# Feed-forward stage: last pair of tiles peeled out of each engine's loop so that nothing is prefetched past the end, and a deeper staging ring for weight rounding

A Trainium2 kernel in raw Bass, reviewed for correctness before it was run.

## The reference

~~~python
import numpy as np
import jax
import jax.numpy as jnp
def _softmax(x, axis=-1):
    return jax.nn.softmax(x, axis=axis)
def _gelu(x):
    return jax.nn.gelu(x, approximate=True)
def _silu(x):
    return jax.nn.silu(x)
def _sigmoid(x):
    return jax.nn.sigmoid(x)
def _layernorm(x, axis=-1, eps=1e-05):
    m = jnp.mean(x, axis=axis, keepdims=True)
    v = jnp.var(x, axis=axis, keepdims=True)
    return (x - m) / jnp.sqrt(v + eps)
def _scatter_add(tgt, idx, src, axis=0):
    return tgt.at[idx].add(src)
def _segment_sum(src, seg, n):
    return jax.ops.segment_sum(src, seg, n)
kernel_name = 'mk_seq_postln_d1_jaxref_r4_5918de'
def setup_inputs(seed: int=0):
    np.random.seed(seed)
    _w = jnp.asarray
    def _L0_attn_setup():
        import jax, jax.numpy as jnp
        import numpy as np
        def _mamba_fwd(hidden_states, in_proj_w, conv_w, conv_b, x_proj_w, dt_proj_w, dt_proj_b, A_log, D_param, out_proj_w):
            Bsz, L, _ = hidden_states.shape
            d_inner = conv_w.shape[0]
            n = A_log.shape[1]
            r = dt_proj_w.shape[1]
            xz = jnp.einsum('bld,ed->ble', hidden_states, in_proj_w)
            x, z = (xz[..., :d_inner], xz[..., d_inner:])
            x_bdl = jnp.transpose(x, (0, 2, 1))
            kern = conv_w[:, None, :]
            xc = jax.lax.conv_general_dilated(x_bdl, kern, window_strides=(1,), padding=[(conv_w.shape[1] - 1, 0)], dimension_numbers=('NCH', 'OIH', 'NCH'), feature_group_count=d_inner)
            xc = xc + conv_b[None, :, None]
            xc = xc * jax.nn.sigmoid(xc)
            u = jnp.transpose(xc, (0, 2, 1))
            x_dbl = jnp.einsum('bld,ed->ble', u, x_proj_w)
            dt_lo = x_dbl[..., :r]
            B_ssm = x_dbl[..., r:r + n]
            C_ssm = x_dbl[..., r + n:]
            delta = jax.nn.softplus(jnp.einsum('blr,dr->bld', dt_lo, dt_proj_w) + dt_proj_b)
            A = -jnp.exp(A_log)
            def step(h, inp):
                d_t, u_t, b_t, c_t = inp
                dA = jnp.exp(d_t[..., None] * A)
                h = dA * h + (d_t * u_t)[..., None] * b_t[:, None, :]
                y_t = jnp.einsum('bdn,bn->bd', h, c_t)
                return (h, y_t)
            h0 = jnp.zeros((Bsz, d_inner, n), dtype=u.dtype)
            xs = (jnp.transpose(delta, (1, 0, 2)), jnp.transpose(u, (1, 0, 2)), jnp.transpose(B_ssm, (1, 0, 2)), jnp.transpose(C_ssm, (1, 0, 2)))
            _, ys = jax.lax.scan(step, h0, xs)
            y = jnp.transpose(ys, (1, 0, 2)) + u * D_param
            y = y * (z * jax.nn.sigmoid(z))
            return jnp.einsum('bld,ed->ble', y, out_proj_w)
        key = jax.random.key(seed)
        ks = jax.random.split(key, 10)
        B, L, D_MODEL = (2, 512, 256)
        D_INNER, N, W, R = (512, 16, 4, 64)
        s = 0.02
        return {'hidden_states': jax.random.normal(ks[0], (B, L, D_MODEL), jnp.float32), 'in_proj_w': jax.random.normal(ks[1], (2 * D_INNER, D_MODEL), jnp.float32) * s, 'conv_w': jax.random.normal(ks[2], (D_INNER, W), jnp.float32) * 0.2, 'conv_b': jax.random.normal(ks[3], (D_INNER,), jnp.float32) * 0.02, 'x_proj_w': jax.random.normal(ks[4], (R + 2 * N, D_INNER), jnp.float32) * s, 'dt_proj_w': jax.random.normal(ks[5], (D_INNER, R), jnp.float32) * R ** (-0.5), 'dt_proj_b': jnp.log(jnp.expm1(jnp.exp(jax.random.uniform(ks[6], (D_INNER,), jnp.float32, np.log(0.001), np.log(0.1)))) + 1e-20), 'A_log': jnp.log(jnp.broadcast_to(jnp.arange(1, N + 1, dtype=jnp.float32), (D_INNER, N))), 'D_param': jnp.ones((D_INNER,), jnp.float32), 'out_proj_w': jax.random.normal(ks[7], (D_MODEL, D_INNER), jnp.float32) * s}
    _L0_attn_in = _L0_attn_setup()
    def _L0_ffn_setup():
        import jax, jax.numpy as jnp
        import numpy as np
        D_IN, D_HID = (256, 1024)
        def _ternary(key, shape):
            return jax.random.randint(key, shape, -1, 2).astype(jnp.float32)
        def _tlin(x, w, s):
            return jnp.einsum('bsi,oi->bso', x, w) * s
        key = jax.random.key(seed)
        ks = jax.random.split(key, 12)
        inv = lambda fan: 1.0 / np.sqrt(fan).astype(np.float32)
        return {'x': jax.random.normal(ks[0], (4, 512, D_IN), dtype=jnp.float32), 'w1_w': _ternary(ks[1], (D_HID, D_IN)), 'w1_s': jax.random.uniform(ks[2], (D_HID,), dtype=jnp.float32) * inv(D_IN), 'w2_w': _ternary(ks[3], (D_HID, D_IN)), 'w2_s': jax.random.uniform(ks[4], (D_HID,), dtype=jnp.float32) * inv(D_IN), 'h1_w': _ternary(ks[5], (D_HID, D_HID)), 'h1_s': jax.random.uniform(ks[6], (D_HID,), dtype=jnp.float32) * inv(D_HID), 'h2_w': _ternary(ks[7], (D_HID, D_HID)), 'h2_s': jax.random.uniform(ks[8], (D_HID,), dtype=jnp.float32) * inv(D_HID), 'w3_w': _ternary(ks[9], (D_IN, D_HID)), 'w3_s': jax.random.uniform(ks[10], (D_IN,), dtype=jnp.float32) * inv(D_HID)}
    _L0_ffn_in = _L0_ffn_setup()
    _d = {'L0_attn_hidden_states': _L0_attn_in['hidden_states'], 'L0_attn_in_proj_w': _L0_attn_in['in_proj_w'], 'L0_attn_conv_w': _L0_attn_in['conv_w'], 'L0_attn_conv_b': _L0_attn_in['conv_b'], 'L0_attn_x_proj_w': _L0_attn_in['x_proj_w'], 'L0_attn_dt_proj_w': _L0_attn_in['dt_proj_w'], 'L0_attn_dt_proj_b': _L0_attn_in['dt_proj_b'], 'L0_attn_A_log': _L0_attn_in['A_log'], 'L0_attn_D_param': _L0_attn_in['D_param'], 'L0_attn_out_proj_w': _L0_attn_in['out_proj_w'], 'L0_ffn_w1_w': _L0_ffn_in['w1_w'], 'L0_ffn_w1_s': _L0_ffn_in['w1_s'], 'L0_ffn_w2_w': _L0_ffn_in['w2_w'], 'L0_ffn_w2_s': _L0_ffn_in['w2_s'], 'L0_ffn_h1_w': _L0_ffn_in['h1_w'], 'L0_ffn_h1_s': _L0_ffn_in['h1_s'], 'L0_ffn_h2_w': _L0_ffn_in['h2_w'], 'L0_ffn_h2_s': _L0_ffn_in['h2_s'], 'L0_ffn_w3_w': _L0_ffn_in['w3_w'], 'L0_ffn_w3_s': _L0_ffn_in['w3_s']}
    _x0 = _d['L0_attn_hidden_states']
    _d['L0_attn_hidden_states'] = jax.random.normal(jax.random.fold_in(jax.random.key(seed), 1), (4, 2048, 256), dtype=_x0.dtype)
    del _x0
    return _d
def reference(L0_attn_hidden_states, L0_attn_in_proj_w, L0_attn_conv_w, L0_attn_conv_b, L0_attn_x_proj_w, L0_attn_dt_proj_w, L0_attn_dt_proj_b, L0_attn_A_log, L0_attn_D_param, L0_attn_out_proj_w, L0_ffn_w1_w, L0_ffn_w1_s, L0_ffn_w2_w, L0_ffn_w2_s, L0_ffn_h1_w, L0_ffn_h1_s, L0_ffn_h2_w, L0_ffn_h2_s, L0_ffn_w3_w, L0_ffn_w3_s):
    def _L0_attn_ref(hidden_states, in_proj_w, conv_w, conv_b, x_proj_w, dt_proj_w, dt_proj_b, A_log, D_param, out_proj_w):
        import jax, jax.numpy as jnp
        import numpy as np
        def _mamba_fwd(hidden_states, in_proj_w, conv_w, conv_b, x_proj_w, dt_proj_w, dt_proj_b, A_log, D_param, out_proj_w):
            Bsz, L, _ = hidden_states.shape
            d_inner = conv_w.shape[0]
            n = A_log.shape[1]
            r = dt_proj_w.shape[1]
            xz = jnp.einsum('bld,ed->ble', hidden_states, in_proj_w)
            x, z = (xz[..., :d_inner], xz[..., d_inner:])
            x_bdl = jnp.transpose(x, (0, 2, 1))
            kern = conv_w[:, None, :]
            xc = jax.lax.conv_general_dilated(x_bdl, kern, window_strides=(1,), padding=[(conv_w.shape[1] - 1, 0)], dimension_numbers=('NCH', 'OIH', 'NCH'), feature_group_count=d_inner)
            xc = xc + conv_b[None, :, None]
            xc = xc * jax.nn.sigmoid(xc)
            u = jnp.transpose(xc, (0, 2, 1))
            x_dbl = jnp.einsum('bld,ed->ble', u, x_proj_w)
            dt_lo = x_dbl[..., :r]
            B_ssm = x_dbl[..., r:r + n]
            C_ssm = x_dbl[..., r + n:]
            delta = jax.nn.softplus(jnp.einsum('blr,dr->bld', dt_lo, dt_proj_w) + dt_proj_b)
            A = -jnp.exp(A_log)
            def step(h, inp):
                d_t, u_t, b_t, c_t = inp
                dA = jnp.exp(d_t[..., None] * A)
                h = dA * h + (d_t * u_t)[..., None] * b_t[:, None, :]
                y_t = jnp.einsum('bdn,bn->bd', h, c_t)
                return (h, y_t)
            h0 = jnp.zeros((Bsz, d_inner, n), dtype=u.dtype)
            xs = (jnp.transpose(delta, (1, 0, 2)), jnp.transpose(u, (1, 0, 2)), jnp.transpose(B_ssm, (1, 0, 2)), jnp.transpose(C_ssm, (1, 0, 2)))
            _, ys = jax.lax.scan(step, h0, xs)
            y = jnp.transpose(ys, (1, 0, 2)) + u * D_param
            y = y * (z * jax.nn.sigmoid(z))
            return jnp.einsum('bld,ed->ble', y, out_proj_w)
        return _mamba_fwd(hidden_states, in_proj_w, conv_w, conv_b, x_proj_w, dt_proj_w, dt_proj_b, A_log, D_param, out_proj_w)
    def _L0_ffn_ref(x, w1_w, w1_s, w2_w, w2_s, h1_w, h1_s, h2_w, h2_s, w3_w, w3_s):
        import jax, jax.numpy as jnp
        import numpy as np
        D_IN, D_HID = (256, 1024)
        def _ternary(key, shape):
            return jax.random.randint(key, shape, -1, 2).astype(jnp.float32)
        def _tlin(x, w, s):
            return jnp.einsum('bsi,oi->bso', x, w) * s
        h = jax.nn.silu(_tlin(x, w1_w, w1_s)) * _tlin(x, w2_w, w2_s)
        h = jax.nn.gelu(_tlin(h, h1_w, h1_s), approximate=False)
        h = jax.nn.gelu(_tlin(h, h2_w, h2_s), approximate=False)
        return _tlin(h, w3_w, w3_s)
    x = L0_attn_hidden_states
    x = _layernorm(x + _L0_attn_ref(x, L0_attn_in_proj_w, L0_attn_conv_w, L0_attn_conv_b, L0_attn_x_proj_w, L0_attn_dt_proj_w, L0_attn_dt_proj_b, L0_attn_A_log, L0_attn_D_param, L0_attn_out_proj_w), axis=-1)
    x = _layernorm(x + _L0_ffn_ref(x, L0_ffn_w1_w, L0_ffn_w1_s, L0_ffn_w2_w, L0_ffn_w2_s, L0_ffn_h1_w, L0_ffn_h1_s, L0_ffn_h2_w, L0_ffn_h2_s, L0_ffn_w3_w, L0_ffn_w3_s), axis=-1)
    return x
_drawn_inputs = setup_inputs
def setup_inputs(seed=0):
    import zlib
    import numpy as np
    out = dict(_drawn_inputs(seed))
    spreads = {'L0_attn_D_param': (1.0, 0.6)}
    factors = {'L0_attn_in_proj_w': 8.0,
     'L0_attn_conv_w': 8.0,
     'L0_attn_conv_b': 8.0,
     'L0_attn_x_proj_w': 8.0,
     'L0_attn_dt_proj_w': 8.0,
     'L0_attn_dt_proj_b': 8.0,
     'L0_attn_A_log': 8.0,
     'L0_attn_out_proj_w': 8.0,
     'L0_ffn_w1_w': 8.0,
     'L0_ffn_w1_s': 8.0,
     'L0_ffn_w2_w': 8.0,
     'L0_ffn_w2_s': 8.0,
     'L0_ffn_h1_w': 8.0,
     'L0_ffn_h1_s': 8.0,
     'L0_ffn_h2_w': 8.0,
     'L0_ffn_h2_s': 8.0,
     'L0_ffn_w3_w': 8.0,
     'L0_ffn_w3_s': 8.0}
    for name, (base, spread) in spreads.items():
        noise = np.random.default_rng([zlib.crc32(name.encode()), seed]).standard_normal(out[name].shape)
        drawn = base * np.exp(spread * noise) if base else spread * noise
        out[name] = jnp.asarray(drawn.astype(out[name].dtype))
    for name, factor in factors.items():
        out[name] = (out[name] * factor).astype(out[name].dtype)
    return out
~~~

## The kernel before

This version passed the check below.

Parts that the change does not touch are left out, as marked.

~~~python
import concourse.bass as bass
from concourse import mybir
from contextlib import ExitStack
import numpy as np
F32 = mybir.dt.float32
F32R = mybir.dt.float32r
BF16 = mybir.dt.bfloat16
I32 = mybir.dt.int32
ALU = mybir.AluOpType
ACT = mybir.ActivationFunctionType
P = 128
BATCH, SEQ, DM = 4, 2048, 256
DI, NS, DTR, TAPS = 512, 16, 64, 4
DH = 1024
NT = 512
TILES_B = SEQ // NT
TILES = BATCH * TILES_B
KM, KI, KH = DM // P, DI // P, DH // P
SUB = NT // P
GD = P // NS
NG = DI // GD
GC = P // GD
QUADS = NG // 4
HALF = P // 2
HRING = 8
EPS = 1e-5
EXP_LN = "natural_log_exp_and_others"
RSQRT_SEED = float(0x5F3759DF)
# ... lines 29 to 32 left out
class Tile:
    def __init__(self, b, tt):
        self.b, self.tt = b, tt
    def count(self, per_tile, n):
        return self.b * (self.OF_STEP * per_tile) + (self.tt * per_tile + n)
    def following(self):
        if self.tt + 1 < self.OF_STEP:
            return type(self)(self.b, self.tt + 1)
        return type(self)(self.b + 1, 0)
class SeqTile(Tile):
    OF_STEP = TILES_B
class PairTile(Tile):
    OF_STEP = 2
CONV_SLOTS = [i for i in range(KI * (TAPS + 1)) if i % (TAPS + 1) > 0]
SILU_U_SLOT = CONV_SLOTS[-1] + 1
XD_SLOTS = range(27, 27 + KI)
ROWS_SLOTS, DT_SLOTS = (XD_SLOTS.stop + 1, XD_SLOTS.stop + 3), (33, 38, 43, 48)
BETWEEN = [i for i in range(DT_SLOTS[0] + 4, NG) if i not in DT_SLOTS]
Z_SLOTS, X_SLOTS = BETWEEN[:KI * KM], BETWEEN[KI * KM:2 * KI * KM]
SILU_Z_SLOT = 58
FRONT_SLOTS = DT_SLOTS[-1] + 11
OUT_SLOTS = {57: ((0, 0, 2),), 58: ((1, 0, 2),), 59: ((0, 3, 3), (1, 3, 3)), 61: ((2, 0, 3),), 62: ((3, 0, 3),)}
SUM_SLOTS = (59, 60, 62, 63)
LEAD = 4
HOLD = {SILU_U_SLOT: 3, SILU_Z_SLOT: 2}
DRING, DBRING = 8, 4
# ... lines 59 to 68 left out
OPENING = SeqTile(0, 0)
SECOND = SeqTile(0, 1)
LAST_ROW = [SeqTile(BATCH - 1, tt) for tt in range(TILES_B)]
def exists(t):
    return not isinstance(t.b, int) or t.b < BATCH
PAST = SeqTile(BATCH, 0)
N_RSTD = 3 + 4 * 4
# ... lines 76 to 89 left out
def mamba_stage(nc, sems, xT, x, in_wT, conv_w, conv_b, xp_wT, dt_wT, dt_b, A_log, D_param, out_wT,
                pick, fold, ident, x1):
    ctx = ExitStack()
    with ctx:
        def sb(name, shape, dt=F32):
            return ctx.enter_context(nc.sbuf_tensor(name, shape, dt))
        def sem(name):
            return sems.enter_context(nc.semaphore(name))
# ... lines 98 to 135 left out
        bank = [ctx.enter_context(nc.psum_tensor(f"bank{i}", [P, NT], F32)) for i in range(8)]
# ... lines 137 to 159 left out
        ln_dve, ln_out = sem("ln_dve"), sem("ln_out")
        waited = sem("waited")
        block = ctx.enter_context(nc.Block())
        WEIGHTS = 12
        @block.sync
        def _(sp):
# ... lines 166 to 185 left out
            load_xT(SECOND)
            def tile(t):
                nxt = t.following()
                rows = slice(t.tt * NT, (t.tt + 1) * NT)
                if exists(nxt.following()):
                    sp.wait_ge(z_mm, t.count(KI, KI))
                    sp.sem_inc(waited, 1)
                    sp.wait_ge(x_mm, nxt.count(KI, KI))
                    sp.sem_inc(waited, 1)
                    load_xT(nxt.following())
                sp.wait_ge(out_sb, t.count(SUB, 1))
                sp.sem_inc(waited, 1)
                sp.dma_start(x_nat[:], x[t.b, rows, :].rearrange("(s p) c -> p s c", p=P)).then_inc(x_in, 16)
                sp.wait_ge(ln_out, t.count(SUB, 2 * SUB))
                sp.sem_inc(waited, 1)
                sp.dma_start(x1[t.b, rows, :].rearrange("(s p) c -> p s c", p=P), res[:]).then_inc(x1_out, 16)
            with sp.Fori(0, BATCH - 1) as b:
                for tt in range(TILES_B):
# ... lines 204 to 208 left out
        def _(pe):
# ... lines 210 to 305 left out
            def project(t, s, k_first, k_last):
                pe.wait_ge(gated, t.count(KI, k_last + 1))
                if k_first == 0:
                    if s < 2:
                        nxt = t.following()
                        if exists(nxt.following()):
                            pe.wait_ge(x_sb, nxt.following().count(KI, 3 + s))
                        elif exists(nxt):
                            pe.wait_ge(z_sb, nxt.count(KI, 3 + s))
                        else:
                            pe.wait_ge(out_sb, t.count(SUB, 1))
# ... lines 317 to 326 left out
            for i in range(NG):
# ... lines 328 to 334 left out
                if i % 4 == 1 and GC + i - 8 >= NG:
                    fold_quad(OPENING, (GC + i - 8 - NG) // 4)
            def tile(t):
                nxt = t.following()
                for i in range(NG):
# ... lines 340 to 358 left out
        def _(act):
# ... lines 360 to 365 left out
            def front(t, i):
# ... lines 367 to 390 left out
                for c in range(KI):
# ... lines 392 to 394 left out
                    if step == 1:
                        act.wait_ge(dt_mm, t.count(KI, c + 1))
                        if t is not OPENING or c > 1:
                            act.wait_ge(delta, t.count(KI, c - 1))
                            act.wait_ge(du_lo, t.count(2 * KI, 2 * c - 2))
# ... lines 400 to 402 left out
                    elif step == 2:
                        act.wait_ge(sp_act, n + 2)
                        act.activation(sp_w[k][:], sp_e[k][:], ACT.Identity, bias=1.0).then_inc(sp_act, 1)
                        if t is not OPENING or c:
                            act.wait_ge(sp_dve, t.count(2 * KI, 2 * c))
                        act.activation(sp_l[:], sp_e[k][:], ACT.Ln, bias=1.0).then_inc(sp_act, 1)
                    elif step == 3:
                        act.activation(sp_r[k][:], x_ps[:], ACT.Relu, bias=dtb[:, c:c + 1]).then_inc(dt_sb, 1)
                    elif step == 7:
                        act.wait_ge(delta, t.count(KI, c + 1))
                        if t is not OPENING:
                            act.wait_ge(d_bc, t.count(NG, GC * (c + 1) - NG))
                        split_high(d_parts, sp_r[k], c, d_hi)
                    elif step == 9:
                        act.wait_ge(du, t.count(KI, c + 1))
                        if t is not OPENING:
                            act.wait_ge(du_bc, t.count(NG, GC * (c + 1) - NG))
                        split_high(du_parts, sp_w[k], c, du_hi)
            def early(t, i):
                if i == X_SLOTS[0]:
                    if t.tt == 0:
                        if t is not OPENING:
                            act.wait_ge(conv_mm, SeqTile(t.b, -1).count(KI, KI))
                        act.activation(xb[:, :, 0:TAPS - 1],
                                       zeros[:, 0:KI * (TAPS - 1)].rearrange("p (k w) -> p k w", k=KI),
                                       ACT.Copy).then_inc(halo, 1)
                    else:
                        act.wait_ge(conv_mm, SeqTile(t.b, t.tt - 1).count(KI, KI))
                        act.wait_ge(x_sb, SeqTile(t.b, t.tt - 1).count(KI, KI))
# ... lines 432 to 446 left out
            def save(t, q):
                act.wait_ge(scanned, t.count(NG, 4 * q + 4 + DRING))
                slot = (4 * q) % HRING
                src = (zeros[:, 0:4] if t.tt == TILES_B - 1 else
                       h[:, slot:slot + 4, NT - 1:NT].rearrange("p a b -> p (a b)"))
                act.activation(state[:, 4 * q:4 * q + 4], src, ACT.Copy).then_inc(saved, 1)
            for i in range(X_SLOTS[0], X_SLOTS[-1] + 2):
                early(OPENING, i)
            for i in range(NG):
                for n in decays_of_slot(i):
                    if n >= NG:
                        decay_of(OPENING, n - NG)
                if i % 4 == 2 and GC + i - 4 >= NG:
                    save(OPENING, (GC + i - 4 - NG) // 4)
                front(OPENING, i)
                early(SECOND, i)
            def tile(t):
                nxt = t.following()
                for i in range(NG):
                    for n in decays_of_slot(i):
                        now, g = at_group(t, n)
                        if exists(now):
                            decay_of(now, g)
                    now, g = at_group(t, GC + i - 4)
                    if i % 4 == 2 and exists(now):
                        save(now, g // 4)
                    if exists(nxt):
                        front(nxt, i)
                    if exists(nxt.following()):
                        early(nxt.following(), i)
            with act.Fori(0, BATCH - 1) as b:
                for tt in range(TILES_B):
                    tile(SeqTile(b, tt))
            for t in LAST_ROW:
                tile(t)
        @block.gpsimd
        def _(pool):
            pool.memset(zeros[:], 0.0).then_inc(zeroed, 1)
            pool.sem_inc(hc_done, HRING)
            def times_c(t, g):
                pool.wait_ge(scanned, t.count(NG, g + 1 + DRING))
# ... lines 488 to 505 left out
            def gate(t, c):
                pool.wait_ge(y_sb, t.count(KI, c + 1 + 1))
                pool.wait_ge(silu_z, t.count(1, 1))
                zs = uz[t.tt % 2]
                pool.tensor_tensor(zs[:, KI + c, :], zs[:, c, :], zs[:, KI + c, :], ALU.mult).then_inc(gated, 1)
            for i in range(NG):
                if GC + i - 1 >= NG:
                    times_c(OPENING, GC + i - 1 - NG)
                front(OPENING, i)
            def tile(t):
                nxt = t.following()
                for i in range(NG):
                    now, g = at_group(t, GC + i - 1)
                    if exists(now):
                        times_c(now, g)
                    if exists(nxt):
                        front(nxt, i)
                    if i % GC == 7:
                        gate(t, i // GC)
            with pool.Fori(0, BATCH - 1) as b:
                for tt in range(TILES_B):
                    tile(SeqTile(b, tt))
            for t in LAST_ROW:
                tile(t)
        @block.vector
        def _(dve):
# ... lines 532 to 540 left out
            dve.tensor_scalar(a_neg[:], a_neg[:], -1.0, None, ALU.mult).then_inc(consts, 1)
            dve.memset(res[:], 0.0).then_inc(out_sb, 1)
            dve.sem_inc(scanned, DRING)
            dve.sem_inc(dub, 2)
            dve.sem_inc(y_sb, 1)
            dve.sem_inc(x1_out, 16)
            def times_b(t, g):
                dve.wait_ge(du_bc, t.count(NG, g + 1))
# ... lines 549 to 585 left out
            def skip(t, c):
                u = uz[t.tt % 2][:, c, :]
                dve.wait_ge(folded, t.count(QUADS, 4 * c + 4 + 2))
                dve.scalar_tensor_tensor(out=u, in0=u, scalar=dpar[:, c:c + 1], in1=p_y[:],
                                         op0=ALU.mult, op1=ALU.add).then_inc(y_sb, 1)
            def residual(t, s):
                dve.wait_ge(out_mm, t.count(SUB, s + 1))
                if s == 0:
                    dve.wait_ge(x_in, t.count(16, 16))
                dve.tensor_tensor(res[:, s, :], p_mm[s % 2][:, 0:DM], x_nat[:, s, :], ALU.add).then_inc(out_sb, 1)
            N_LN = 2 * SUB + 1 + N_RSTD
            STATS_SLOT, AGGR_SLOT, RSTD_SLOT = 1, 5, 6
            SCALE_SLOT = 29
            def norm(t, i):
                def done(n):
                    dve.wait_ge(ln_dve, t.count(N_LN, n))
                if STATS_SLOT <= i < STATS_SLOT + SUB:
                    s = i - STATS_SLOT
                    if s == 0:
                        dve.wait_ge(out_sb, t.count(SUB, 1))
                    dve.bn_stats(stats[:, s, :], res[:, s, :]).then_inc(ln_dve, 1)
                elif i == AGGR_SLOT:
                    done(SUB)
                    dve.sem_inc(waited, 1)
                    for s in range(SUB):
                        dve.bn_aggr(mv[:, s, :], stats[:, s, :]).then_inc(ln_dve, 1)
# ... lines 612 to 618 left out
                elif SCALE_SLOT <= i < SCALE_SLOT + SUB:
                    s = i - SCALE_SLOT
                    done(N_LN)
                    dve.tensor_scalar(res[:, s, :], res[:, s, :], mv[:, s, 0:1], y4[:, s:s + 1],
                                      ALU.subtract, ALU.mult).then_inc(ln_out, 1)
            for i in range(NG):
                if i >= NG - GC:
# ... lines 626 to 628 left out
                front(OPENING, i)
            def tile(t):
                nxt = t.following()
                for i in range(NG):
                    now, g = at_group(t, GC + i)
                    if exists(now):
                        times_b(now, g)
                    norm(t, i)
                    now, g = at_group(t, GC + i - 1)
                    if exists(now):
                        scan(now, g)
                    if exists(nxt):
                        front(nxt, i)
                    if i % GC == 6:
                        skip(t, i // GC)
                    if i in SUM_SLOTS:
                        if i == SUM_SLOTS[0]:
                            dve.wait_ge(ln_out, t.count(SUB, SUB))
                            dve.wait_ge(x1_out, t.count(16, 16))
                        residual(t, SUM_SLOTS.index(i))
            with dve.Fori(0, BATCH - 1) as b:
                for tt in range(TILES_B):
                    tile(SeqTile(b, tt))
            for t in LAST_ROW:
                tile(t)
            for i in range(SCALE_SLOT + SUB):
                norm(PAST, i)
W_COLS = (2 * KM + 2 * KH) * DH + KH * DM
W1_AT, W2_AT, H1_AT, H2_AT, W3_AT = 0, KM * DH, 2 * KM * DH, (2 * KM + KH) * DH, (2 * KM + 2 * KH) * DH
def ffn_stage(nc, sems, ctx, split, branch, weights, x1, scales, s3, ident, out):
    tag = "s_" if split else "g_"
    WT = F32R if split else F32
    parts = 2 if split else 1
    def sb(name, shape, dt=F32):
        return ctx.enter_context(nc.sbuf_tensor(tag + name, shape, dt))
    def sem(name):
        return sems.enter_context(nc.semaphore(tag + name))
    x_nat = [sb(f"x_nat{i}", [P, SUB, DM]) for i in range(2)]
    x_t = [[sb(f"x_t{i}{j}", [P, KM, NT], WT) for j in range(parts)] for i in range(2)]
    acts = [[sb(f"act{i}{j}", [P, KH, NT], WT) for j in range(parts)] for i in range(2)]
    hring = [sb(f"h{i}", [P, NT]) for i in range(3)] if split else None
    silu_t = [sb(f"silu{i}", [P, NT]) for i in range(2)]
    res = sb("res", [P, SUB, DM])
    sc = sb("sc", [P, 4, KH])
    s3b = sb("s3b", [P, DM])
    idn = sb("idn", [P, P])
    stats = sb("stats", [P, SUB, 6])
    mv = sb("mv", [P, SUB, 2])
    var4, y4, a4 = sb("var4", [P, SUB]), sb("y4", [P, SUB]), sb("a4", [P, SUB])
    bank = [ctx.enter_context(nc.psum_tensor(f"{tag}bank{i}", [P, NT], F32)) for i in range(8)]
    p_w1, p_w2, p_h, p_o = bank[0:2], bank[2:4], bank[4:6], bank[6:8]
    consts_in, stored = sem("consts_in"), sem("stored")
    x_in = [sem("x_in0"), sem("x_in1")]
    tr_mm, w1_mm, w2_mm, h_mm, o_mm = (sem(s) for s in ("tr_mm", "w1_mm", "w2_mm", "h_mm", "o_mm"))
    xt_hi, xt_lo = sem("xt_hi"), sem("xt_lo")
    silu, gate, gelu = sem("silu"), sem("gate"), sem("gelu")
    hi, lo = sem("hi"), sem("lo")
    scaled, summed = sem("scaled"), sem("summed")
    ln_dve, ln_out = sem("ln_dve"), sem("ln_out")
    waited = sem("waited")
    STEPS = TILES // PairTile.OF_STEP
    first = PairTile(0, 0)
    L3 = 3 * KH
    block = ctx.enter_context(nc.Block())
    @block.sync
    def _(sp):
        def body():
            for k in range(4):
                sp.dma_start(sc[:, k, :], scales[k]).then_inc(consts_in, 16)
            sp.dma_start(s3b[:], s3).then_inc(consts_in, 16)
            sp.dma_start(idn[:], ident).then_inc(consts_in, 16)
            def load(t):
                row = t.b * (2 * NT) + t.tt * NT
                if t is not first:
                    row = row % (BATCH * SEQ)
                sp.dma_start(x_nat[t.tt][:], x1[bass.ds(row, NT), :].rearrange("(s p) c -> p s c", p=P))\
                  .then_inc(x_in[t.tt], 16)
            load(first)
            with sp.Fori(0, STEPS) as b:
                for tt in range(2):
                    t = PairTile(b, tt)
                    sp.wait_ge(summed, t.count(SUB, SUB))
                    sp.sem_inc(waited, 1)
                    load(t.following())
                    sp.wait_ge(ln_out, t.count(SUB, SUB))
                    sp.sem_inc(waited, 1)
                    sp.dma_start(out[bass.ds(b * (2 * NT) + tt * NT, NT), :]
                                 .rearrange("(s p) c -> p s c", p=P), res[:]).then_inc(stored, 16)
            sp.wait_ge(stored, 16 * TILES + 16)
        branch(sp, body)
    @block.tensor
    def _(pe):
        def body():
            pe.wait_ge(consts_in, 16 * 6)
            def product(dst, n_k, w_at, ins, rows_w, cols, wait=None):
                for k in range(n_k):
                    if wait:
                        wait(k)
                    for j in range(parts):
                        last = pe.matmul(dst, weights[:, w_at + k * rows_w + cols:w_at + k * rows_w + cols + P],
                                         ins[j][:, k, :], start=k == 0 and j == 0,
                                         stop=k == n_k - 1 and j == parts - 1)
                return last
            def transposes(t):
                pe.wait_ge(x_in[t.tt], t.b * 16 + 16)
                for k in range(KM):
                    if t is not first:
                        pe.wait_ge(scaled, PairTile(t.b, t.tt - 1).count(SUB, SUB))
                    for s in range(SUB):
                        last = pe.transpose(p_o[k][:, s * P:(s + 1) * P], x_nat[t.tt][:, s, k * P:(k + 1) * P],
                                            idn[:])
                    last.then_inc(tr_mm, 1)
            def gated(t):
                pe.wait_ge(xt_lo if split else xt_hi, t.count(KM, KM))
                for m in range(KH):
                    pe.wait_ge(silu, t.count(KH, m + 1))
                    product(p_w1[m % 2][:], KM, W1_AT, x_t[t.tt], DH, m * P).then_inc(w1_mm, 1)
                    pe.wait_ge(gate, t.count(KH, m + 1))
                    product(p_w2[m % 2][:], KM, W2_AT, x_t[t.tt], DH, m * P).then_inc(w2_mm, 1)
            def hidden(t, layer):
                w_at = (H1_AT, H2_AT)[layer]
                done = lo if split else (gate, gelu)[layer]
                def arrived(k):
                    if split:
                        pe.wait_ge(lo, t.count(L3, layer * KH + k + 1))
                    elif layer == 0:
                        pe.wait_ge(gate, t.count(KH, k + 1 + 2))
                    else:
                        pe.wait_ge(gelu, t.count(2 * KH, k + 1 + 2))
                for m in range(KH):
                    pe.wait_ge(gelu, t.count(2 * KH, layer * KH + m + 1))
                    product(p_h[m % 2][:], KH, w_at, acts[layer], DH, m * P,
                            arrived if m == 0 else None).then_inc(h_mm, 1)
                    if layer == 1 and m == 3:
                        transposes(t.following())
            def output(t):
                for s in range(SUB):
                    if s < 2:
                        nxt = t.following()
                        pe.wait_ge(xt_lo if split else xt_hi, nxt.count(KM, s + 1))
                    else:
                        pe.wait_ge(scaled, t.count(SUB, s - 1 + 4))
                    for k in range(KH):
                        if s == 0:
                            if split:
                                pe.wait_ge(lo, t.count(L3, 2 * KH + k + 1))
                            else:
                                pe.wait_ge(gelu, t.count(2 * KH, KH + k + 1 + 2))
                        for j in range(parts):
                            last = pe.matmul(p_o[s % 2][:, 0:DM], acts[0][j][:, k, s * P:(s + 1) * P],
                                             weights[:, W3_AT + k * DM:W3_AT + (k + 1) * DM],
                                             start=k == 0 and j == 0, stop=k == KH - 1 and j == parts - 1)
                    last.then_inc(o_mm, 1)
            transposes(first)
            gated(first)
            with pe.Fori(0, STEPS) as b:
                for tt in range(2):
                    t = PairTile(b, tt)
                    hidden(t, 0)
                    hidden(t, 1)
                    output(t)
                    gated(t.following())
        branch(pe, body)
    @block.scalar
    def _(act):
        def body():
            act.wait_ge(consts_in, 16 * 6)
            act.sem_inc(silu, 2)
            act.sem_inc(gelu, 2)
            def transposed(t):
                for k in range(KM):
                    act.wait_ge(tr_mm, t.count(KM, k + 1))
                    act.activation(x_t[t.tt][0][:, k, :], p_o[k][:], ACT.Copy).then_inc(xt_hi, 1)
            def high(t, c):
                if c < KH:
                    act.wait_ge(gate, t.count(KH, c + 1 + 2))
                else:
                    act.wait_ge(gelu, t.count(2 * KH, c - KH + 1 + 2))
                act.activation(acts[(c // KH) % 2][0][:, c % KH, :], hring[c % 3][:], ACT.Copy).then_inc(hi, 1)
            def gated(t):
                for m in range(KH):
                    act.wait_ge(w1_mm, t.count(KH, m + 1))
                    if m > 1 or t is not first:
                        act.wait_ge(gate, t.count(KH, m - 2 + 1 + 2))
                    act.activation(silu_t[m % 2][:], p_w1[m % 2][:], ACT.Silu,
                                   scale=sc[:, 0, m:m + 1]).then_inc(silu, 1)
                    if split and m:
                        high(t, m - 1)
                if split:
                    high(t, KH - 1)
            def hidden(t, layer):
                for m in range(KH):
                    c = (layer + 1) * KH + m
                    act.wait_ge(h_mm, t.count(2 * KH, layer * KH + m + 1))
                    if split:
                        act.wait_ge(lo, t.count(L3, c - 2))
                        dst = hring[c % 3][:]
                    else:
                        dst = acts[1 - layer][0][:, m, :]
                    act.activation(dst, p_h[m % 2][:], ACT.Gelu,
                                   scale=sc[:, 2 + layer, m:m + 1]).then_inc(gelu, 1)
                    if split:
                        high(t, c)
                    if layer == 1 and m == 4:
                        transposed(t.following())
            transposed(first)
            gated(first)
            with act.Fori(0, STEPS) as b:
                for tt in range(2):
                    t = PairTile(b, tt)
                    hidden(t, 0)
                    hidden(t, 1)
                    gated(t.following())
        branch(act, body)
    @block.vector
    def _(dve):
        def body():
            dve.wait_ge(consts_in, 16 * 6)
            dve.sem_inc(gate, 2)
            dve.sem_inc(scaled, 4)
            dve.sem_inc(summed, 4)
            dve.sem_inc(stored, 16)
            def transposed(t):
                if split:
                    for k in range(KM):
                        dve.wait_ge(xt_hi, t.count(KM, k + 1))
                        dve.tensor_tensor(x_t[t.tt][1][:, k, :], p_o[k][:], x_t[t.tt][0][:, k, :].bitcast(F32),
                                          ALU.subtract).then_inc(xt_lo, 1)
            def low(t, c):
                a = acts[(c // KH) % 2]
                dve.wait_ge(hi, t.count(L3, c + 1))
                dve.tensor_tensor(a[1][:, c % KH, :], hring[c % 3][:], a[0][:, c % KH, :].bitcast(F32),
                                  ALU.subtract).then_inc(lo, 1)
            def gated(t):
                for m in range(KH):
                    dve.wait_ge(w2_mm, t.count(KH, m + 1))
                    dve.wait_ge(silu, t.count(KH, m + 1 + 2))
                    if split and (m > 2 or t is not first):
                        dve.wait_ge(lo, t.count(L3, m - 2))
                    dst = hring[m % 3][:] if split else acts[0][0][:, m, :]
                    dve.scalar_tensor_tensor(out=dst, in0=p_w2[m % 2][:], scalar=sc[:, 1, m:m + 1],
                                             in1=silu_t[m % 2][:], op0=ALU.mult, op1=ALU.mult).then_inc(gate, 1)
                    if split and m:
                        low(t, m - 1)
                if split:
                    low(t, KH - 1)
            def hidden(t, layer):
                for m in range(KH):
                    if split:
                        low(t, (layer + 1) * KH + m)
                    if layer == 1 and m == 4:
                        transposed(t.following())
            def residual(t):
                for s in range(SUB):
                    dve.wait_ge(o_mm, t.count(SUB, s + 1))
                    if s == 0:
                        dve.wait_ge(stored, t.count(16, 16))
                    dve.tensor_tensor(res[:, s, :], p_o[s % 2][:, 0:DM], s3b[:], ALU.mult).then_inc(scaled, 1)
                    dve.wait_ge(scaled, t.count(SUB, s + 1 + 4))
                    dve.tensor_tensor(res[:, s, :], res[:, s, :], x_nat[t.tt][:, s, :], ALU.add).then_inc(summed, 1)
            N_LN = 2 * SUB + 1 + 3 + 16
            def norm(t):
                count = [2 * SUB]
                def link(ins):
                    count[0] += 1
                    ins.then_inc(ln_dve, 1)
                    dve.wait_ge(ln_dve, t.count(N_LN, count[0]))
                dve.wait_ge(summed, t.count(SUB, SUB + 4))
                for s in range(SUB):
                    dve.bn_stats(stats[:, s, :], res[:, s, :]).then_inc(ln_dve, 1)
                dve.wait_ge(ln_dve, t.count(N_LN, SUB))
                dve.sem_inc(waited, 1)
                for s in range(SUB):
                    dve.bn_aggr(mv[:, s, :], stats[:, s, :]).then_inc(ln_dve, 1)
                dve.wait_ge(ln_dve, t.count(N_LN, 2 * SUB))
                link(dve.tensor_copy(var4[:], mv[:, :, 1:2].rearrange("p a b -> p (a b)")))
                for n in range(N_RSTD):
                    link(rstd_step(dve, n, var4, y4, a4))
                for s in range(SUB):
                    dve.tensor_scalar(res[:, s, :], res[:, s, :], mv[:, s, 0:1], y4[:, s:s + 1],
                                      ALU.subtract, ALU.mult).then_inc(ln_out, 1)
            transposed(first)
            gated(first)
            with dve.Fori(0, STEPS) as b:
                for tt in range(2):
                    t = PairTile(b, tt)
                    hidden(t, 0)
                    hidden(t, 1)
                    residual(t)
                    gated(t.following())
                    norm(t)
        branch(dve, body)
def weight_pieces(a):
    for name in ("w1T", "w2T", "h1T", "h2T", "w3T"):
        w = a[name]
        for k in range(w.shape[0] // P):
            yield w[k * P:(k + 1) * P, :]
def round_weights(nc, sems, ctx, a, flag):
    pieces = list(weight_pieces(a))
    n, ring = len(pieces), 4
    cols = [piece.shape[1] for piece in pieces]
    at = [sum(cols[:i]) for i in range(n)]
    weights = ctx.enter_context(nc.sbuf_tensor("weights_r", [P, W_COLS], F32R))
    with ExitStack() as own:
        stage = [own.enter_context(nc.sbuf_tensor(f"stage{i}", [P, DH], F32)) for i in range(ring)]
        lost = [own.enter_context(nc.sbuf_tensor(f"lost{i}", [P, DH], BF16)) for i in range(2)]
        ones = own.enter_context(nc.sbuf_tensor("ones", [P, P], BF16))
        losses = own.enter_context(nc.sbuf_tensor("losses", [P, 1], F32))
        total = own.enter_context(nc.psum_tensor("total", [P, NT], F32))
        loaded = [sems.enter_context(nc.semaphore(f"w_loaded{i}")) for i in range(ring)]
        ones_set, rounded, took, counted, summed, checked = (
            sems.enter_context(nc.semaphore(s)) for s in
            ("ones_set", "w_rounded", "w_took", "w_counted", "w_summed", "w_checked"))
        with nc.Block() as block:
            @block.sync
            def _(sp):
                for i, piece in enumerate(pieces):
                    if i >= ring:
                        sp.wait_ge(took, i - ring + 1)
                    sp.dma_start(stage[i % ring][:, 0:cols[i]], piece).then_inc(loaded[i % ring], 16)
            @block.scalar
            def _(act):
                for i in range(n):
                    act.wait_ge(loaded[i % ring], 16 * (i // ring + 1))
                    act.activation(weights[:, at[i]:at[i] + cols[i]], stage[i % ring][:, 0:cols[i]],
                                   ACT.Copy).then_inc(rounded, 1)
            @block.vector
            def _(dve):
                dve.memset(ones[:], 1.0).then_inc(ones_set, 1)
                for i in range(n):
                    dve.wait_ge(rounded, i + 1)
                    if i >= 2:
                        dve.wait_ge(counted, i - 1)
                    dve.tensor_tensor(lost[i % 2][:, 0:cols[i]], stage[i % ring][:, 0:cols[i]],
                                      weights[:, at[i]:at[i] + cols[i]].bitcast(F32),
                                      ALU.not_equal).then_inc(took, 1)
# ... lines 965 to 971 left out
            def _(pe):
                pe.wait_ge(ones_set, 1)
                for i in range(n):
                    pe.wait_ge(took, i + 1)
                    first_col = 0
                    while first_col < cols[i]:
                        width = min(NT, cols[i] - first_col)
                        last = pe.matmul(total[:, 0:width], ones[:], lost[i % 2][:, first_col:first_col + width],
                                         start=i == 0 and first_col == 0,
                                         stop=i == n - 1 and first_col + width == cols[i])
                        first_col += width
                    last.then_inc(counted, 1)
    return weights
def load_float32_weights(nc, sems, ctx, a, branch):
    weights = ctx.enter_context(nc.sbuf_tensor("weights_f32", [P, W_COLS], F32))
    loaded = sems.enter_context(nc.semaphore("weights_f32_in"))
    with nc.Block() as block:
        @block.sync
        def _(sp):
# ... lines 991 to 997 left out
            branch(sp, body)
    return weights
def program(nc, a, x1, out):
    with ExitStack() as sems:
# ... lines 1002 to 1006 left out
        flag = sems.enter_context(nc.sbuf_tensor("flag", [P, 1], I32))
        def when(value):
            def branch(eng, body):
                exact = eng.value_load(flag[0:1, 0:1], min_val=0, max_val=1)
                with eng.If(exact == value):
                    body()
            return branch
        with ExitStack() as ctx:
            weights = round_weights(nc, sems, ctx, a, flag)
            ffn_stage(nc, sems, ctx, True, when(1), weights, x1_rows, scales, a["s3"], ident, out_rows)
        with ExitStack() as ctx:
            weights = load_float32_weights(nc, sems, ctx, a, when(0))
            ffn_stage(nc, sems, ctx, False, when(0), weights, x1_rows, scales, a["s3"], ident, out_rows)
def shape_constants():
# ... lines 1021 to 1024 left out
    for d in range(GD):
        for n in range(NS):
            row = d * NS + n
            for which in range(HALF // GD):
                pick[which * GD + d, which, row] = 1
                pick[HALF + which * GD + d, which, row] = 1
            for step in range(4):
                fold[row, step, step * GD + d] = 1
            ident[DTR + n, 1, row] = 1
            ident[DTR + NS + n, 2, row] = 1
    return pick, fold, ident
def kernel(**inputs):
    import concourse.bacc as bacc
    from concourse.bass_utils import run_bass_kernel_spmd
    v = {k.removeprefix("L0_"): np.asarray(x) for k, x in inputs.items()}
    pick, fold, ident = shape_constants()
    def column(x):
        return np.ascontiguousarray(x.reshape(-1, P).T)
    a_log = v["attn_A_log"].reshape(KI, 4, 4, GD, NS).transpose(3, 4, 0, 2, 1).reshape(P, NG)
    arrays = {
# ... lines 1045 to 1057 left out
    aps = {k: nc.dram_tensor(f"in_{k}", x.shape, mybir.dt.from_np(x.dtype), kind="ExternalInput").ap()
           for k, x in arrays.items()}
    x1 = nc.dram_tensor("x1", (BATCH, SEQ, DM), F32, kind="Internal").ap()
    out = nc.dram_tensor("out", (BATCH, SEQ, DM), F32, kind="ExternalOutput").ap()
    program(nc, aps, x1, out)
    r = run_bass_kernel_spmd(nc, [{f"in_{k}": x for k, x in arrays.items()}], core_ids=[0])
    return r.results[0]["out"]
~~~

## The change

Each engine's loop in `ffn_stage` used to prefetch, transpose and run the first gated layer for a tile past the last one, with the row wrapped round to stay in bounds. The loops now run `STEPS - 1` trips, and the last pair is written out with Python integers, so `exists(t.following())` drops that surplus work when the kernel is built. `round_weights` stages twelve weight pieces instead of four, so more loads are in flight while ScalarE rounds and VectorE compares.

~~~diff
--- before.py
+++ after.py
@@ -687,8 +687,11 @@
     ln_dve, ln_out = sem("ln_dve"), sem("ln_out")
     waited = sem("waited")
     STEPS = TILES // PairTile.OF_STEP
     first = PairTile(0, 0)
+    last_pair = [PairTile(STEPS - 1, tt) for tt in range(2)]
+    def exists(t):
+        return not isinstance(t.b, int) or t.b < STEPS
     L3 = 3 * KH
     block = ctx.enter_context(nc.Block())
     @block.sync
     def _(sp):
@@ -698,23 +701,25 @@
             sp.dma_start(s3b[:], s3).then_inc(consts_in, 16)
             sp.dma_start(idn[:], ident).then_inc(consts_in, 16)
             def load(t):
                 row = t.b * (2 * NT) + t.tt * NT
-                if t is not first:
-                    row = row % (BATCH * SEQ)
                 sp.dma_start(x_nat[t.tt][:], x1[bass.ds(row, NT), :].rearrange("(s p) c -> p s c", p=P))\
                   .then_inc(x_in[t.tt], 16)
-            load(first)
-            with sp.Fori(0, STEPS) as b:
-                for tt in range(2):
-                    t = PairTile(b, tt)
+            def tile(t):
+                if exists(t.following()):
                     sp.wait_ge(summed, t.count(SUB, SUB))
                     sp.sem_inc(waited, 1)
                     load(t.following())
-                    sp.wait_ge(ln_out, t.count(SUB, SUB))
-                    sp.sem_inc(waited, 1)
-                    sp.dma_start(out[bass.ds(b * (2 * NT) + tt * NT, NT), :]
-                                 .rearrange("(s p) c -> p s c", p=P), res[:]).then_inc(stored, 16)
+                sp.wait_ge(ln_out, t.count(SUB, SUB))
+                sp.sem_inc(waited, 1)
+                sp.dma_start(out[bass.ds(t.b * (2 * NT) + t.tt * NT, NT), :]
+                             .rearrange("(s p) c -> p s c", p=P), res[:]).then_inc(stored, 16)
+            load(first)
+            with sp.Fori(0, STEPS - 1) as b:
+                for tt in range(2):
+                    tile(PairTile(b, tt))
+            for t in last_pair:
+                tile(t)
             sp.wait_ge(stored, 16 * TILES + 16)
         branch(sp, body)
     @block.tensor
     def _(pe):
@@ -758,14 +763,14 @@
                 for m in range(KH):
                     pe.wait_ge(gelu, t.count(2 * KH, layer * KH + m + 1))
                     product(p_h[m % 2][:], KH, w_at, acts[layer], DH, m * P,
                             arrived if m == 0 else None).then_inc(h_mm, 1)
-                    if layer == 1 and m == 3:
+                    if layer == 1 and m == 3 and exists(t.following()):
                         transposes(t.following())
             def output(t):
                 for s in range(SUB):
                     if s < 2:
-                        nxt = t.following()
+                        nxt = t.following() if exists(t.following()) else t
                         pe.wait_ge(xt_lo if split else xt_hi, nxt.count(KM, s + 1))
                     else:
                         pe.wait_ge(scaled, t.count(SUB, s - 1 + 4))
                     for k in range(KH):
@@ -778,17 +783,21 @@
                             last = pe.matmul(p_o[s % 2][:, 0:DM], acts[0][j][:, k, s * P:(s + 1) * P],
                                              weights[:, W3_AT + k * DM:W3_AT + (k + 1) * DM],
                                              start=k == 0 and j == 0, stop=k == KH - 1 and j == parts - 1)
                     last.then_inc(o_mm, 1)
+            def tile(t):
+                hidden(t, 0)
+                hidden(t, 1)
+                output(t)
+                if exists(t.following()):
+                    gated(t.following())
             transposes(first)
             gated(first)
-            with pe.Fori(0, STEPS) as b:
+            with pe.Fori(0, STEPS - 1) as b:
                 for tt in range(2):
-                    t = PairTile(b, tt)
-                    hidden(t, 0)
-                    hidden(t, 1)
-                    output(t)
-                    gated(t.following())
+                    tile(PairTile(b, tt))
+            for t in last_pair:
+                tile(t)
         branch(pe, body)
     @block.scalar
     def _(act):
         def body():
@@ -828,18 +837,22 @@
                     act.activation(dst, p_h[m % 2][:], ACT.Gelu,
                                    scale=sc[:, 2 + layer, m:m + 1]).then_inc(gelu, 1)
                     if split:
                         high(t, c)
-                    if layer == 1 and m == 4:
+                    if layer == 1 and m == 4 and exists(t.following()):
                         transposed(t.following())
+            def tile(t):
+                hidden(t, 0)
+                hidden(t, 1)
+                if exists(t.following()):
+                    gated(t.following())
             transposed(first)
             gated(first)
-            with act.Fori(0, STEPS) as b:
+            with act.Fori(0, STEPS - 1) as b:
                 for tt in range(2):
-                    t = PairTile(b, tt)
-                    hidden(t, 0)
-                    hidden(t, 1)
-                    gated(t.following())
+                    tile(PairTile(b, tt))
+            for t in last_pair:
+                tile(t)
         branch(act, body)
     @block.vector
     def _(dve):
         def body():
@@ -875,9 +888,9 @@
             def hidden(t, layer):
                 for m in range(KH):
                     if split:
                         low(t, (layer + 1) * KH + m)
-                    if layer == 1 and m == 4:
+                    if layer == 1 and m == 4 and exists(t.following()):
                         transposed(t.following())
             def residual(t):
                 for s in range(SUB):
                     dve.wait_ge(o_mm, t.count(SUB, s + 1))
@@ -906,27 +919,31 @@
                     link(rstd_step(dve, n, var4, y4, a4))
                 for s in range(SUB):
                     dve.tensor_scalar(res[:, s, :], res[:, s, :], mv[:, s, 0:1], y4[:, s:s + 1],
                                       ALU.subtract, ALU.mult).then_inc(ln_out, 1)
+            def tile(t):
+                hidden(t, 0)
+                hidden(t, 1)
+                residual(t)
+                if exists(t.following()):
+                    gated(t.following())
+                norm(t)
             transposed(first)
             gated(first)
-            with dve.Fori(0, STEPS) as b:
+            with dve.Fori(0, STEPS - 1) as b:
                 for tt in range(2):
-                    t = PairTile(b, tt)
-                    hidden(t, 0)
-                    hidden(t, 1)
-                    residual(t)
-                    gated(t.following())
-                    norm(t)
+                    tile(PairTile(b, tt))
+            for t in last_pair:
+                tile(t)
         branch(dve, body)
 def weight_pieces(a):
     for name in ("w1T", "w2T", "h1T", "h2T", "w3T"):
         w = a[name]
         for k in range(w.shape[0] // P):
             yield w[k * P:(k + 1) * P, :]
 def round_weights(nc, sems, ctx, a, flag):
     pieces = list(weight_pieces(a))
-    n, ring = len(pieces), 4
+    n, ring = len(pieces), 12
     cols = [piece.shape[1] for piece in pieces]
     at = [sum(cols[:i]) for i in range(n)]
     weights = ctx.enter_context(nc.sbuf_tensor("weights_r", [P, W_COLS], F32R))
     with ExitStack() as own:
~~~

## The check

The check is the build for the chip, then a run in the instruction-level simulator with its race detector on. The run must end, and the outputs must be finite and agree with the reference within bounds. The ways it can end:

A. it passes
B. a data race: two accesses to the same memory (SBUF, PSUM or DRAM) that nothing orders, a PSUM bank conflict among them
C. a semaphore race: a wait that different increments can meet, or an increment or clear that is not ordered with a wait and can change what the wait sees
D. deadlock or hang: instructions wait on each other for ever, whether the build finds the cycle, the simulator stops, or the run times out
E. NaN or inf turns up in an output or on the way
F. wrong values: finite, but they differ from the reference by more than the check allows
G. a read of memory that was never written or still holds another tile's data, or an access out of bounds
H. the build refuses the kernel: no space, an operand or instruction that the hardware rules do not allow, or a check of the builder such as low-precision accumulation
I. the chip stops the program with an error

## The review, before the run

**Trip ranges.** `STEPS` is 16 // 2 = 8. The loops cover b = 0..6, and `last_pair` is (7,0) and (7,1). A loop variable is not an `int`, so `exists` is true throughout the loop, where the largest following tile is (7,0). Only (7,1) has a following tile, (8,0), that does not exist. The loads of (7,0) and (7,1) start at rows 7168 and 7680, so dropping the `%` keeps every row below 8192.

**Least trusted place: `p_o` in the last `output`.** Earlier, `transposes(t.following())` waited for `scaled` of the previous tile. `output` then waited for the next tile's `xt_lo`. That chain kept TensorE from overwriting `p_o[0]` and `p_o[1]` while VectorE still read the previous tile's s = 2 and 3.

For (7,1) the transposes are gone. `nxt` falls back to `t`, and `pe.wait_ge(xt_lo ..., nxt.count(KM, s + 1))` has already been met by `gated(7,1)`, so it orders nothing. Something else must order VectorE's reads of `p_o` in `residual(7,0)` before the new matmuls.

- VectorE runs `residual(7,0)`, `gated(7,1)`, `norm(7,0)`, `hidden(7,1)` in that order.
- Inside `residual(7,0)` it waits for `scaled` up to `t.count(SUB, s + 1 + 4)` = 56 + 8 = 64. That is 60 real increments after the seed of 4, so all reads of (7,0) are complete.
- Only later does it increment `gate` and `lo` for (7,1).
- Before the first matmul of `output(7,1)`, TensorE waits for `lo` at `t.count(L3, 2 * KH + k + 1)`. The order is transitive, and s = 1 follows in program order.
- On the unsplit path, `arrived` in layer 0 waits for `gate` of (7,1), which comes after the same residual.

For s = 2 and 3 the `scaled` wait is unchanged. By the Trainium skill's PSUM page an overlap of two engines on a bank would be an error, but none is left open here.

**Semaphore totals.**
- `x_in[0]` and `x_in[1]` each get 8 loads = 128, and the last wait is 7·16 + 16 = 128.
- `stored`: seed 16 + 16 stores·16 = 272, the final `16 * TILES + 16`. `residual(7,1)` waits for 256, so the store of (7,0) is done before `res` is overwritten.
- `ln_out`: (7,1) waits for 64, and 16 tiles·4 = 64.
- `transposes(7,1)` waits for `scaled` at 60, which is 56 real increments, all through (6,1).
- `gelu`: the first hidden product of (7,1) waits for 241, so 239 real. That frees `p_h[0]`, last used at m = 6.

**Deadlock.** SP issues the load of (7,1) in tile (7,0), before it waits for `ln_out`. TensorE, ScalarE and VectorE skip the transposes and gated layer of (8,0) under the same predicate. No engine waits for a count that only the dropped work would give.

**`x_nat`.** The load of (7,1) waits for `summed` at 60, which is 56 real, so `residual(6,1)` is finished with that buffer.

**Last `norm`.** It now follows `residual` directly, but still waits for `summed` at `SUB + 4`, and the `ln_dve` links are unchanged.

**Ring of 12.** There are 2 + 2 + 8 + 8 + 8 = 28 pieces. Slot i is reloaded only after `took` reaches i − 11, which follows both VectorE's comparison and, through `rounded`, ScalarE's read. `loaded[i % ring]` waits for 16, 32 and 48, never with two loads of one slot in flight. `lost` keeps its own ring of 2 and its `counted` wait.

**Space.** `weights_r` takes 88 KiB, the stage 48 KiB and `lost` 4 KiB, about 140 KiB against the roughly 208 KiB usable by the SBUF page. The stage is released before `ffn_stage` allocates. Reuse across stages rests on the block boundaries, as before. Eight more semaphores should fit; the mamba declarations are not all shown, which leaves a small doubt.

**Numerics and uninitialised reads.** No arithmetic on a real tile changes. Each buffer read in the last pair is written for that pair.

Chances: A 91%, B 3%, C 1%, D 1%, E 0.5%, F 1%, G 0.5%, H 1.5%, I 0.5%.
Forecast: A

## The result

The version passed the check.

## Which parts matter

Each of these was run through the same check:

- the change without its part at lines 702 to 716 (from `if t is not first:`) of the kernel before: passed the check
- the change without its part at lines 762 to 767 (from `if layer == 1 and m == 3:`) of the kernel before: deadlocked ("DeadlockException: Deadlock detected! / simulate(): machine quiescent with 9 timeline(s) still parked — deadlock: /   core 0 I-16167: parked on SemWait { wait: SyncWait { sync_type: semaphore, id: 182, ant_name: Some("s_ln_out"), wait_mode: sem_ge_imm, wait_value: Some(64), wait_reg: None }, receive_overhead_ns: 0 }")

## Why

The change takes surplus work off four engines at once. It holds because each dropped producer's consumers are dropped, or in `output` pointed back at `t`, under the same condition, and because one ordering chain that disappears has a replacement.

**Producers and consumers of the tile past the end.** `exists` is true inside the loops, since `t.b` is not an `int` there. In `last_pair` it is false only for `(8,0)`, the tile after `(7,1)`. SP then makes 8 loads into `x_nat[0]`, so `x_in[0]` ends at 128. The last wait by TensorE, `pe.wait_ge(x_in[t.tt], t.b * 16 + 16)` for `(7,0)`, asks for exactly 128.

The runs with a part left out show which way the dependence goes.

- With the old SP loop kept, the check passed. SP loads one surplus tile into `x_nat[0]` from row 0. Before that it waits for `summed` at 64, which is 60 real increments after the seed of 4. `residual(7,0)`, the last reader of `x_nat[0]`, is therefore finished, and nobody waits for the extra 16. Here that surplus producer did no harm.
- With TensorE's old lines kept in `hidden` and `output`, the run deadlocked. In code order, TensorE is in `hidden(7,1)`, layer 1, after the product for m = 3. It calls `transposes` for `(8,0)`, which waits for `x_in[0]` at 8·16 + 16 = 144, and the new SP stops at 128. SP is in its tile `(7,1)`, past the skipped load. It is parked on `s_ln_out` at 64, as the message says. That count needs `norm(7,1)`, which comes after `residual(7,1)`, which waits for `o_mm` from the `output(7,1)` that TensorE never reaches. The message prints one of nine parked timelines, so TensorE's wait is read from the code.

The part left out also holds the second TensorE line, `nxt = t.following() if exists(t.following()) else t`. Reverted alone, it would ask for `xt_lo` at 33 where the total is 32, so it should hang as well (not run). The guards in ScalarE and VectorE look equally needed: `transposed` for `(8,0)` would wait for `tr_mm` at 33 or `xt_hi` at 33, both of which end at 32 (not run).

**The banks `p_o` in the last `output`.** With `nxt = t`, the wait for `xt_lo` asks for 31 and 32, which `gated(7,1)` has already met. It orders nothing against VectorE's reads in `residual(7,0)`. The replacement is `pe.wait_ge(lo, t.count(L3, 2 * KH + k + 1))`, which is 377 for k = 0. VectorE gives that count in `hidden(7,1)`, after `residual(7,0)` and its own wait for `scaled` at 64. TensorE's earlier waits, for `gate` in `gated(7,1)` from m = 2 and for `lo` in `hidden(7,1)`, give the same order sooner.

**The result buffer.** `dve.wait_ge(stored, t.count(16, 16))` for `(7,1)` is 256: the seed of 16 plus 15 stores. SP's final wait, `16 * TILES + 16`, is 272 and is met by the 16th store.

**The staging ring.** `ring` appears in the buffer count, the `loaded` semaphores, `sp.wait_ge(took, i - ring + 1)` and `16 * (i // ring + 1)`. Raising it to 12 moves all of them together. Piece 12 waits for `took` at 1, after piece 0 has been rounded and compared. A literal 4 left in `16 * (i // ring + 1)` would have made ScalarE wait at piece 4 for 32 on `loaded[4]`, which would stop at 16 (not run).

**Not settled.** The deadlock message names an `s_` semaphore, so that run was in the split stage. No run shown is known to execute the `g_` branch; its order rests on reading. No run isolates the ring or any single guard.

## On a chip

The pass does not show that the dropped work and the deeper ring save time on a chip; nothing printed measures it. The Trainium skill's page on ScalarE activation tables describes an activation function as a piecewise cubic whose fit has an error bound (it names gelu, not silu), and nothing shown says whether the simulator evaluates those tables, so the error on a chip is open.

## The review in hindsight

The forecast was right. The deciding step was naming `p_o` in the last `output` as least trusted: the review saw that the fallback wait "has already been met by `gated(7,1)`, so it orders nothing", and went on to find the real order through `lo` and the `scaled` wait at 64. The totals for `x_in`, `stored` and `ln_out` are correct.

The deadlock paragraph is sound but thinner. "No engine waits for a count that only the dropped work would give" rests on the shared predicate; of the semaphores that the dropped work fed, the review gives numbers only for `x_in`. Setting `xt_lo`, `xt_hi` and `tr_mm` totals of 32 beside the 33 that a missed guard would demand would have closed the transpose guards by count; `w1_mm` and `w2_mm`, at 128 against 129, do the same for `gated` on ScalarE and VectorE. The runs also show that the parts are not equally important: once SP stops loading, reverting TensorE's lines in `hidden` and `output` together deadlocks, while SP's own part could be left out and still pass.

## What to carry to other kernels

When surplus prefetch is cut from the end of a pipeline, list every wait that the surplus work used to satisfy and compare its last demanded count with the new total. Then find each buffer order that the surplus waits gave, as for `p_o` here, and name the wait that now gives it. The surplus load with no waiter passed in the run with the old SP loop, where its row was wrapped into bounds, its buffer had no reader left and SP still waited, through `stored` at 272, for the store that it issued after the load; before leaving such a load in, check all three, and check what may reuse the buffer before the load lands. A waiter left behind after its load is gone deadlocks, and the timeline printed may be a downstream victim, not the engine that kept the old code.
